# A change to a kernel

A Trainium2 kernel in raw Bass. Each change is traced through the code before it is run; then its result is given, and at the end why.

## The inputs

The reference program's inputs, by name, type and shape:

~~~text
x: float32 [4096, 128]
adj: float32 [4096, 4096]
L0_gnn_W_proj: float32 [128, 128]
L0_gnn_b_proj: float32 [128]
L0_gnn_W_gcn: float32 [128, 128]
L0_gnn_b_gcn: float32 [128]
L0_ffn_Wg: float32 [8, 128]
L0_ffn_bg: float32 [8]
L0_ffn_W1: float32 [8, 512, 128]
L0_ffn_b1: float32 [8, 512]
L0_ffn_W2: float32 [8, 128, 512]
L0_ffn_b2: float32 [8, 128]
~~~

## The kernel

This version passes the check below. Parts that the changes do not touch are left out, as marked.

~~~python
import numpy as np
import concourse.bass as bass
from concourse import mybir
from contextlib import ExitStack
P = 128
IW = 512
CK = 4
WS = 128.0
WX = 16.0
ROW = 130
TS = 256
def gnn_moe_layer(nc, x, adj_tiles, adj_rows, w_proj, b_proj, w_gcn, b_gcn,
                  w_gate, b_gate, w1, b1, w2, b2, out):
    fp32, bf16, fp16, i32 = mybir.dt.float32, mybir.dt.bfloat16, mybir.dt.float16, mybir.dt.int32
    ALU, ACT, AX = mybir.AluOpType, mybir.ActivationFunctionType, mybir.AxisListType
    N, D = x.shape
    C = N // P
    TOPK = 350
    EPS = 1e-5
    E, H = b2.shape[0], w1.shape[2]
    HB = H // P
    NB = N // IW
    NK = C // CK
    NBUF = 4
    R = 4
    SEG = P // R
    STEPS = 15
    SUB = IW // P
    PIECES = [(0, CK), (CK, 3 * CK), (3 * CK, C)]
    XG = 4
    Q = 2 * SUB
# ... lines 32 to 45 stand in the diff
    NCH = NB * NK
    ORDER = list(range(1, NB // 2 + 1)) + [0] + list(range(NB // 2 + 1, NB))
    START = [19, 27, 35, 43, 47, 51, 58, 65]
    POOLED = 4
    AT_ADD, AT_NORM, AT_TURN, AT_COPY, AT_GATE = 1, 2, 3, 3, 4
    AT_CHOOSE, AT_SECOND, AT_EXP, AT_PLACE, AT_PROB, AT_ASSIGN = 4, 5, 5, 6, 6, 6
    LATER = [2] * POOLED + [0] * (NB - POOLED)
    OUT = 1
    FIX = NK + OUT + 2
    STEP0 = FIX + 7
    TIE = STEP0 + STEPS
    FFN = NCH + 1
    END = START[-1] + AT_ASSIGN + 1
    FIRST = START[SIX - 1] + LATER[SIX - 1] + AT_ASSIGN + 1
    NOWHERE = 1 << 20
    xs = nc.dram_tensor("routed_rows", (E * RS + TS, ROW), fp32).ap()
    ys = nc.dram_tensor("expert_rows", (2 * N, D), fp32).ap()
    ctx = ExitStack()
    with ctx:
        ctx.enter_context(nc.allow_low_precision(reason="counts of at most 128 are exact"))
        def sb(name, shape, dt=fp32):
            return ctx.enter_context(nc.sbuf_tensor(name, shape, dt))
        def sem(name):
            return ctx.enter_context(nc.semaphore(name))
        xres = sb("xres", [P, C, D])
        g_sb = sb("g_sb", [P, C, D])
        feat_t = sb("feat_t", [P, N])
        w1h, w1l = sb("w1h", [P, E, H], fp16), sb("w1l", [P, E, H], fp16)
        w2h, w2l = sb("w2h", [P, E, HB, D], fp16), sb("w2l", [P, E, HB, D], fp16)
        wstage = sb("wstage", [P, 4, PW])
        abuf = sb("abuf", [P, NBUF, CK, IW])
        tbuf = sb("tbuf", [P, NBUF, CK, IW])
        marks = sb("marks", [P, 2, CK, IW], bf16)
        aug = sb("aug", [P, 2, 2, SUB, ROW])
        xnt = sb("xnt", [P, IW])
        t_flat = tbuf[:, :, :, :].rearrange("p a b c -> p (a b c)")
        xnorm_t = feat_t
# ... lines 83 to 97 stand in the diff
                 for v in (nrm[:, :, :].rearrange("p c d -> p (c d)"), xnt[:, :],
                           aug_flat[:, 2 * IW:3 * IW], aug_flat[:, 3 * IW:4 * IW])]
        ones_f = sb("ones_f", [P, P])
        ones_bf = sb("ones_bf", [P, P], bf16)
        before = sb("before", [P, P], bf16)
        same_row = sb("same_row", [P, P], bf16)
        before_row = sb("before_row", [P, P], bf16)
        ones_h = sb("ones_h", [P, P], fp16)
        wp_sb = sb("wp_sb", [P, D])
        wg_sb = sb("wg_sb", [P, D])
        bp_sb = sb("bp_sb", [P, 1])
        bg_sb = sb("bg_sb", [P, 1])
        gate_w = sb("gate_w", [P, E])
        gate_b = sb("gate_b", [P, E])
        b1_sb = sb("b1_sb", [P, E * HB])
        b1_f = sb("b1_f", [E * HB, P])
        b1_h = sb("b1_h", [E * HB, 2, P], fp16)
        b2_f = sb("b2_f", [2, E, D])
        b2_h = sb("b2_h", [2, E, D], fp16)
        b2_hl = sb("b2_hl", [P, E, D], fp16)
        pidx = sb("pidx", [P, 1], i32)
# ... lines 119 to 125 left out
        rowid = sb("rowid", [P, C], i32)
# ... lines 127 to 136 left out
        redo_i = sb("redo_i", [1, 1], i32)
        nflag = sb("nflag", [1, 1])
        nrounds = sb("nrounds", [1, 1], i32)
        top = sb("top", [1, 8])
        ids = sb("ids", [1, 8], i32)
# ... lines 142 to 147 left out
        bits = sb("bits", [P, STEPS, 4], i32)
        thr = sb("thr", [P, 1])
        cand = sb("cand", [P, 4], i32)
# ... lines 151 to 154 left out
        fixrow = sb("fixrow", [P, D])
# ... lines 156 to 161 left out
        eidx_i = sb("eidx_i", [P, SUB, E], i32)
# ... lines 163 to 167 left out
        dest = sb("dest", [P, 2, C], i32)
        place = sb("place", [P, Q, E])
        slots = sb("slots", [P, 2, Q], i32)
        base = sb("base", [P, E])
        base_i = sb("base_i", [P, E], i32)
        pad = sb("pad", [P, 2, ROW])
        tnum_i = sb("tnum_i", [1, NTA, E], i32)
        tnum = sb("tnum", [1, NTA, E])
        table = wstage[0:1, :, :].rearrange("o (k x) w -> o k (x w)", k=2).rearrange("o k (t e) -> o k t e", e=E)
        past = table[:, 0, 0:NTA, :]
        jump = table[:, 1, 0:NTA, :]
        tiles = sb("tiles", [1, E])
        tiles_i = sb("tiles_i", [1, E], i32)
# ... lines 181 to 184 left out
        first_e = sb("first_e", [1, N1], i32)
        first_r = sb("first_r", [1, N1], i32)
        tile_e = sb("tile_e", [1, NTA])
        tile_ei = sb("tile_ei", [1, NTA], i32)
        tile_r = sb("tile_r", [1, NTA])
        tile_ri = sb("tile_ri", [1, NTA], i32)
        pad_i = sb("pad_i", [1, E], i32)
        bank = [ctx.enter_context(nc.psum_tensor(f"bank{i}", [P, 512], fp32)) for i in range(8)]
        ps_feat, ps_cnt = bank[0:2], bank[2:4]
        ps_x2, ps_xn = bank[4], bank[5]
        class Space:
            def __init__(self, x2, xn, small):
                self.x2, self.xn = x2, xn
                self.gate = small[:, 0:SUB * E]
                self.place = small[:, 64:64 + Q * E].rearrange("p (q e) -> p q e", e=E)
                self.total = small[:, 64 + Q * E:64 + Q * E + E]
        in_stream, in_tiles = Space(ps_x2, ps_xn, bank[6]), Space(bank[5], bank[7], bank[7])
        def space(i):
            return in_tiles if i == NB - 1 else in_stream
        ps_ncand = bank[7][:, 0:4]
        ps_tie = bank[7][:, 8:10]
        ps_flag = bank[7][:, 16:18]
# ... lines 207 to 213 stand in the diff
        s_x = [sem(f"s_xpiece{i}") for i in range(len(PIECES))]
        s_w = sem("s_w")
        s_small = sem("s_small")
        s_wst = [sem(f"s_wst{i}") for i in range(4)]
        s_fold = sem("s_fold")
        s_whi = sem("s_whi")
        s_split = sem("s_split")
        s_b1t = sem("s_b1t")
        s_b1 = sem("s_b1")
        s_b1row = sem("s_b1row")
        s_one = sem("s_one")
        s_const = sem("s_const")
        s_ident = sem("s_ident")
        s_pool = sem("s_pool")
        s_dve = sem("s_dve")
        s_xn1 = sem("s_xn1")
        s_tr = sem("s_tr")
        s_trc = sem("s_trc")
# ... lines 232 to 255 left out
        s_spare = sem("s_spare")
# ... lines 257 to 281 left out
                self.cut = sem("s_cut" + v)
                self.ax = sem("s_ax" + v)
                self.r3 = sem("s_r3" + v)
                self.score = sem("s_score" + v)
                self.df = sem("s_df" + v)
                self.ex = sem("s_ex" + v)
                self.oh = sem("s_oh" + v)
                self.meta = sem("s_meta" + v)
                self.r4 = sem("s_r4" + v)
                self.sl = sem("s_sl" + v)
                self.scat = [sem(f"s_scat{i}" + v) for i in range(2)]
        early, general = RoundSems("_early"), RoundSems("_general")
        routed, rerouted = RouteSems(""), RouteSems("_again")
        fixed_early = sem("s_fixed_early")
        s_padb = sem("s_padb")
        s_padr = sem("s_padr")
        s_first = sem("s_first")
# ... lines 299 to 306 stand in the diff
        s_y = sem("s_y")
        s_yo = sem("s_yo")
        s_sc = [sem(f"s_sc{i}") for i in range(NX)]
        s_yl = [sem(f"s_yl{i}") for i in range(NK)]
        s_sum = sem("s_sum")
        s_out = sem("s_out")
        def fetch_rows(eng, f, r):
            eng.wait_ge(f.ids, r + 1)
            eng.sem_inc(s_spare, 1)
            for q in range(R):
                row = eng.value_load(ids[0:1, q:q + 1], min_val=0, max_val=N - 1)
                eng.dma_start(rowval[q * SEG:(q + 1) * SEG, :], adj_rows[bass.ds(row, 1), :]
                              .rearrange("o (s f) -> s (o f)", s=SEG)).then_inc(f.rows, 16)
        def load_experts(nc, eng, table_e, t, n):
            return nc.values_load_multi_w_load_instructions(
                table_e[0:1, bass.ds(t, n)], engines=[eng.engine], min_val=0, max_val=E - 1,
                skip_runtime_bounds_check_because="an expert is min(count, E - 1) of nonnegative counts")[1]
        def read_redo(eng):
            eng.wait_ge(s_redo, 1)
            eng.sem_inc(s_spare, 1)
            return eng.value_load(redo_i[0:1, 0:1], min_val=0, max_val=N)
        def read_rounds(eng):
            eng.wait_ge(s_nr, 1)
            eng.sem_inc(s_spare, 1)
            return eng.value_load(nrounds[0:1, 0:1], min_val=1, max_val=N // R)
        def norm_scale(eng, link, c0, n, fused=True):
# ... lines 333 to 337 left out
            eng.tensor_scalar(vr, vr, 1.0 / D, EPS, ALU.mult, ALU.add)
# ... lines 339 to 344 left out
            link(eng.tensor_scalar(rs.bitcast(i32), vr.bitcast(i32), -0.5, float(0x5F3759DF), ALU.mult, ALU.add))
            link(eng.tensor_scalar(vr, vr, -0.5, None, ALU.mult))
            for step in range(3):
                link(eng.tensor_tensor(tp, rs, rs, ALU.mult))
                link(eng.tensor_tensor(tp, tp, vr, ALU.mult))
                if fused:
                    last = eng.scalar_tensor_tensor(rs, tp, 1.5, rs, ALU.add, ALU.mult)
                else:
                    link(eng.tensor_scalar(tp, tp, 1.5, None, ALU.add))
                    last = eng.tensor_tensor(rs, rs, tp, ALU.mult)
                if step < 2:
                    link(last)
            return last
        block = ctx.enter_context(nc.Block())
        @block.sync
        def _(sp):
# ... lines 361 to 374 left out
            sp.dma_start(xs[E * RS:E * RS + TS, :].rearrange("(s p) w -> p s w", p=P), pad[:, :, :]
                         ).then_inc(s_pads, 16)
            redo = read_redo(sp)
            with sp.If(redo > 0):
                sp.wait_ge(routed.xn, NB - 1)
                sp.dma_start(xres[:, :, :], x.rearrange("(c p) d -> p c d", p=P)).then_inc(s_xre, 16)
                sp.wait_ge(s_key, 1)
                sp.dma_start(keyrow.rearrange("o (p t) -> o p t", p=P),
                             key[:, :].rearrange("p (o t) -> p o t", o=1)).then_inc(s_keyrow, 16)
                rounds = read_rounds(sp)
                with sp.Fori(0, rounds) as r:
                    fetch_rows(sp, general, r)
                sp.wait_ge(rerouted.scat[0], NB // 2 * Q * 16)
                sp.wait_ge(rerouted.scat[1], (NB // 2 - 1) * Q * 16)
                sp.wait_ge(s_first, 2)
            def pad_rows():
                sp.wait_ge(s_padr, 1)
                for e in range(E):
                    row = sp.value_load(pad_i[0:1, e:e + 1], min_val=0, max_val=E * RS - TS)
                    sp.dma_start(xs[bass.ds(row, TS), :].rearrange("(p s) w -> p s w", p=P), pad[:, :, :]
# ... lines 395 to 401 stand in the diff
            for i in range(2):
                sp.wait_ge(routed.scat[i], SIX // 2 * Q * 16)
            sp.wait_ge(s_first, 1)
            sp.sem_inc(s_spare, 1)
# ... lines 406 to 412 stand in the diff
            sp.wait_ge(s_pads, 16 * (E + 1))
            for i in range(2):
# ... lines 415 to 438 stand in the diff
                             ).then_inc(s_yl[g], 16)
            sp.wait_ge(s_out, NK * 16)
        @block.gpsimd
        def _(pool):
            links = [0]
            def link(ins):
                links[0] += 1
                ins.then_inc(s_pool, 1)
                pool.wait_ge(s_pool, links[0])
            link(pool.memset(ident[:, :], 0.0))
            pool.affine_select(out=ident[:, :], in_=ident[:, :], compare_op=ALU.not_equal, fill=1.0, base=0,
                               pattern=[[-1, P]], channel_multiplier=1).then_inc(s_ident, 1)
            pool.dma_start(b1_sb[:, :], b1).then_inc(s_small, 16)
            pool.dma_start(gate_w[:, :], w_gate).then_inc(s_small, 16)
            pool.dma_start(gate_b[:, :], b_gate.rearrange("(o e) -> o e", o=1).to_broadcast([P, E])).then_inc(s_small, 16)
            for i in range(2):
                pool.dma_start(b2_f[i:i + 1, :, :], b2.rearrange("(o e) d -> o e d", o=1)).then_inc(s_small, 16)
            w_in = [w1.rearrange("p e h -> p (e h)"), w2.rearrange("p e b d -> p (e b d)")]
            def load_weights(i):
                if i >= 4:
                    pool.wait_ge(s_split, i - 3)
                pool.dma_start(wstage[:, i % 4, :], w_in[1 - i // NPC][:, i % NPC * PW:(i % NPC + 1) * PW]
                               ).then_inc(s_wst[i % 4], 16)
            pool.wait_ge(s_xn1, NK)
            for i in range(4):
                load_weights(i)
            pool.memset(ones_bf[:, :], 1.0)
            pool.memset(ones_f[:, :], 1.0)
            pool.wait_ge(s_ident, 1)
            link(pool.tensor_scalar(fold[:, :], ident[:, :], WX, 0.0, ALU.mult, ALU.add))
            link(pool.affine_select(out=fold[:, :], in_=fold[:, :], compare_op=ALU.is_ge, fill=-WX, base=P - 2,
# ... lines 470 to 476 stand in the diff
            grid = [[-SEG, R], [0, SEG]]
            link(pool.affine_select(out=same_row[:, :].rearrange("p (r s) -> p r s", r=R),
                                    in_=ones_bf[:, :].rearrange("p (r s) -> p r s", r=R),
                                    compare_op=ALU.is_ge, fill=0.0, base=0, pattern=grid, channel_multiplier=1))
            link(pool.affine_select(out=same_row[:, :].rearrange("p (r s) -> p r s", r=R),
                                    in_=same_row[:, :].rearrange("p (r s) -> p r s", r=R),
                                    compare_op=ALU.is_ge, fill=0.0, base=SEG - 1, pattern=[[SEG, R], [0, SEG]],
                                    channel_multiplier=-1))
            link(pool.tensor_tensor(before_row[:, :], before[:, :], same_row[:, :], ALU.mult))
            pool.iota(rowid[:, :], [[P, C]], base=1, channel_multiplier=1)
            pool.iota(dest[:, :, :].rearrange("p k (g c) -> p k g c", c=CK), [[CK, 2], [2 * IW, NK], [1, CK]], base=0,
                      channel_multiplier=2 * CK)
            pool.iota(eidx_i[:, :, :], [[0, SUB], [-1, E]], base=E, channel_multiplier=0)
            pool.iota(base_i[:, :], [[RS, E]], base=0, channel_multiplier=0)
            pool.iota(tnum_i[:, :, :], [[1, NTA], [0, E]], base=0, channel_multiplier=0)
            link(pool.iota(pidx[:, :], [[0, 1]], base=0, channel_multiplier=1))
            for b in range(STEPS):
# ... lines 494 to 500 left out
            pool.memset(pad[:, :, D:D + 1].bitcast(i32), NOWHERE).then_inc(s_padb, 1)
# ... lines 502 to 518 left out
            def unit_column():
                pool.wait_ge(s_gp, NK)
                row = aug[:, :, :, :, 0:D].bitcast(fp16)
                pool.memset(row[:, :, :, :, 2 * D - 1:2 * D], 0.0)
                pool.memset(row[:, :, :, :, D - 1:D], 1.0).then_inc(s_one, 1)
            def bias_row():
                pool.wait_ge(s_b1, 2)
                pool.wait_ge(s_split, 2 * NPC)
                for v, dst in enumerate((w1h, w1l)):
                    pool.dma_start(dst[P - 1:P, :, :].rearrange("o e (b p) -> o (e b) p", p=P),
                                   b1_h[:, v, :].rearrange("r (o p) -> r o p", o=1)).then_inc(s_b1row, 16)
            def scatter(i, rs):
# ... lines 531 to 533 left out
                for k in range(2):
                    for cc in range(SUB):
                        pool.indirect_dma_start(
                            xs, bass.IndirectOffsetOnAxis(ap=slots[:, i % 2, k * SUB + cc:k * SUB + cc + 1], axis=0),
                            aug[:, i % 2, k, cc, :], None).then_inc(rs.scat[i % 2], 16)
            def scale(i, b, rs):
                pool.wait_ge(rs.st, i + 1)
                norm_scale(pool, link, b * SUB, SUB, fused=False).then_inc(rs.ns, 1)
            unit_column()
            for i in range(8, 2 * NPC):
                load_weights(i)
            bias_row()
            for i, b in enumerate(ORDER):
                if i < POOLED:
                    scale(i, b, routed)
                if i:
                    scatter(i - 1, routed)
            redo = read_redo(pool)
# ... lines 552 to 572 stand in the diff
            def link(ins):
                chain[1] += 1
                ins.then_inc(chain[0], 1)
                dve.wait_ge(chain[0], chain[1])
            def normal_group(g):
                if g >= XG:
                    dve.wait_ge(s_tr, g - XG + 1)
                for c in range(g * CK, (g + 1) * CK):
                    ins = dve.tensor_scalar(xnorm[g % XG][:, c % CK, :], xres[:, c, :], mean[:, c:c + 1],
                                            rstd[:, c:c + 1], ALU.subtract, ALU.mult)
                ins.then_inc(s_xn1, 1)
            for i, (c0, c1) in enumerate(PIECES):
                dve.wait_ge(s_x[i], 16)
                for c in range(c0, c1):
                    last = dve.bn_stats(stats[:, c, :], xres[:, c, :])
                link(last)
                link(norm_scale(dve, link, c0, c1 - c0))
# ... lines 590 to 598 left out
            def pick_rows(f, r, row):
                links[0] = 0
                rlink(f, r, dve.max(top[:, :], row))
                dve.tensor_scalar(ids[:, :], top[:, :], -1.0, 0.0, ALU.add, ALU.max).then_inc(f.ids, 1)
                dve.scalar_tensor_tensor(row, row, top[:, R - 1:R], row, ALU.is_lt, ALU.mult)
# ... lines 604 to 608 left out
            def count_candidates(f, r, b):
                rlink(f, r, dve.tensor_tensor(cand[:, :], bits[:, b, :], thr[:, :].bitcast(i32).to_broadcast([P, 4]),
# ... lines 611 to 613 left out
                for k in range(1, 4):
                    last = dve.tensor_scalar(rowbf[:, k, :], rowval[:, :], cand[:, k:k + 1].bitcast(fp32), None,
                                             ALU.is_ge, ALU.add, accum_out=ncand[:, k:k + 1])
                last.then_inc(f.part, 1)
# ... lines 618 to 640 left out
            def write_features(f, r):
                dve.wait_ge(f.fix, r + 1)
                dve.sem_inc(s_spare, 1)
                rows = [dve.value_load(ids[0:1, q:q + 1], min_val=0, max_val=N - 1) for q in range(R)]
                for q in range(R):
                    rlink(f, r, dve.tensor_copy(feat_t[:, bass.ds(rows[q], 1)], fixed[:, q:q + 1]))
# ... lines 647 to 655 left out
            def add_features(i, b, rs, scale=False):
# ... lines 657 to 662 left out
                for cc in range(SUB):
                    last = dve.bn_stats(stats[:, b * SUB + cc, :], xres[:, b * SUB + cc, :])
                if scale:
                    link(last)
                    last = norm_scale(dve, link, b * SUB, SUB)
                last.then_inc(rs.ns if scale else rs.st, 1)
            def normalise(i, b, rs):
# ... lines 670 to 673 left out
                for cc in range(SUB):
                    c = b * SUB + cc
                    last = dve.tensor_scalar(nrm[:, cc, :], xres[:, c, :], mean[:, c:c + 1],
                                             rstd[:, c:c + 1], ALU.subtract, ALU.mult)
                last.then_inc(rs.xn, 1)
            def cut_rows(i, rs):
# ... lines 680 to 682 left out
                if i == 0:
                    dve.wait_ge(s_one, 2)
                dve.wait_ge(rs.xn, i + 1)
                row = aug[:, q, 0, :, 0:D].bitcast(fp16)
                dve.tensor_copy(row[:, :, 0:D - 1], nrm[:, :, 0:D - 1]).then_inc(rs.cut, 1)
                dve.wait_ge(rs.cut, 2 * i + 1)
                dve.tensor_tensor(row[:, :, D:2 * D - 1], nrm[:, :, 0:D - 1], row[:, :, 0:D - 1], ALU.subtract
# ... lines 690 to 704 left out
            def probabilities(i, b, rs):
                q = i % 2
                for k in range(2):
                    dve.tensor_copy(aug[:, q, k, :, D].bitcast(i32), dest[:, k, b * SUB:(b + 1) * SUB])
# ... lines 709 to 712 left out
                dve.tensor_copy(aug[:, q, 0, :, D + 1], p1[:, :])
                dve.tensor_tensor(aug[:, q, 1, :, D + 1], ex[:, :], p1[:, :], ALU.mult).then_inc(rs.meta, 1)
# ... lines 715 to 728 left out
            def mark_positive(n):
                ib, k = n // NK, n % NK
                mark, bits_in = marks[:, ib % 2, :, :], abuf[:, n % NBUF, :, :].bitcast(i32)
# ... lines 732 to 744 left out
            def split_piece(i):
                j = i % NPC
                if i < NPC:
                    hi, lo = w2h[:, j, :, :].rearrange("p b d -> p (b d)"), w2l[:, j, :, :].rearrange("p b d -> p (b d)")
                    src = wstage[:, i % 4, :]
                    dve.wait_ge(s_wst[i % 4], (i // 4 + 1) * 16)
                    dve.tensor_scalar(hi, src, WS, None, ALU.mult).then_inc(s_whi, 1)
                    dve.wait_ge(s_whi, i + 1)
                    dve.scalar_tensor_tensor(lo, src, WS, hi, ALU.mult, ALU.subtract).then_inc(s_split, 1)
                else:
                    dve.wait_ge(s_fold, j + 1)
                    dve.tensor_copy(w1h[:, j, :], bank[4 + j % 2][:, :]).then_inc(s_whi, 1)
                    dve.wait_ge(s_whi, i + 1)
                    dve.tensor_tensor(w1l[:, j, :], bank[4 + j % 2][:, :], w1h[:, j, :], ALU.subtract
                                      ).then_inc(s_split, 1)
            def split_bias():
                dve.wait_ge(s_b1t, 1)
                link(dve.tensor_scalar(b1_f[:, :], bank[7][0:E * HB, 0:P], WX, None, ALU.mult))
# ... lines 763 to 776 left out
            TT = [1, NTA, E]
            def find_tiles(expert, row, last):
# ... lines 779 to 784 left out
                link(dve.scalar_tensor_tensor(tile_r[:, :], tnum[:, :, 0], float(TS), tile_r[:, :], ALU.mult, ALU.add))
                if last:
# ... lines 787 to 789 left out
                return dve.tensor_scalar(row[:, :], tile_r[:, 0:n], float(E * RS), None, ALU.min)
            def count_tiles(shift):
                link(dve.tensor_tensor(tiles[:, :], base[0:1, :], base_i[0:1, :], ALU.subtract))
                link(dve.tensor_scalar(tiles_i[:, :], tiles[:, :], 1.0 / TS, shift, ALU.mult, ALU.add))
                link(dve.tensor_copy(tiles[:, :], tiles_i[:, :]))
            def first_tiles():
                count_tiles(-0.5 + 0.5 / TS)
                link(dve.tensor_tensor_scan(ends[:, :], ones_f[0:1, 0:E], tiles[:, :], 0.0, ALU.mult, ALU.add))
                link(dve.tensor_tensor(used[:, 0:E], tiles[:, :], ends[:, :], ALU.subtract))
                link(dve.tensor_scalar(used[:, 0:E], used[:, 0:E], float(N1), 0.0, ALU.add, ALU.max))
                link(dve.tensor_tensor(used[:, 0:E], used[:, 0:E], tiles[:, :], ALU.min))
                dve.memset(used[:, E:E + 1], 0.0)
                link(dve.tensor_scalar(skip[:, :], tiles[:, :], -float(TS), float(RS), ALU.mult, ALU.add))
                find_tiles(first_e, first_r, False).then_inc(s_first, 1)
            def last_tiles():
                dve.tensor_copy(pad_i[:, :], base[0:1, :]).then_inc(s_padr, 1)
                count_tiles(0.5 - 0.5 / TS)
                link(dve.tensor_scalar(skip[:, :], tiles[:, :], -float(TS), float(RS), ALU.mult, ALU.add))
                link(dve.scalar_tensor_tensor(skip[:, :], used[:, 1:E + 1], float(TS), skip[:, :], ALU.mult, ALU.add))
                link(dve.tensor_tensor(tiles[:, :], tiles[:, :], used[:, 0:E], ALU.subtract))
                link(dve.tensor_tensor_scan(ends[:, :], ones_f[0:1, 0:E], tiles[:, :], 0.0, ALU.mult, ALU.add))
                dve.tensor_scalar(used_0[:, :], used[:, 0:1], float(TS), -float(N1 * TS), ALU.mult, ALU.add)
                link(dve.tensor_scalar(ends[:, :], ends[:, :], float(N1), None, ALU.add))
                find_tiles(tile_ei, tile_ri, True).then_inc(s_tab, 1)
            def route_steps(n):
                for i, b in enumerate(ORDER):
                    if n == START[i] + AT_ADD:
                        add_features(i, b, routed, scale=(i >= POOLED))
# ... lines 818 to 872 left out
            with dve.If(redo > 0):
# ... lines 874 to 885 left out
                with dve.Fori(0, rounds) as r:
# ... lines 887 to 890 left out
                        raise_threshold(general, r, b)
                    count_ties(general, r)
                    mask_rows(general, r)
                    rows_turned(general, r)
                    write_features(general, r)
                dve.memset(tmp[:, :], 0.0).then_inc(s_fixed, 1)
                dve.wait_ge(s_fixed, 1)
                dve.wait_ge(s_xre, 16)
                for i, b in enumerate(ORDER[:NB - 1]):
                    add_features(i, b, rerouted, scale=True)
                    normalise(i, b, rerouted)
                    cut_rows(i, rerouted)
                    choose(i, b, rerouted)
                    choose_second(i, b, rerouted)
                    probabilities(i, b, rerouted)
                    assign(i, rerouted)
                first_tiles()
# ... lines 908 to 918 stand in the diff
                    dve.wait_ge(s_relu, t * 2 + half + 1)
# ... lines 920 to 937 stand in the diff
                link(dve.tensor_tensor(xb, xb, yin[:, g, 0, :, :], ALU.add))
                dve.tensor_tensor(xb, xb, yin[:, g, 1, :, :], ALU.add).then_inc(s_sum, 1)
        @block.scalar
        def _(act):
            act.dma_start(bp_sb[:, :], b_proj.rearrange("(p o) -> p o", o=1)).then_inc(s_w, 16)
            act.dma_start(wp_sb[:, :], w_proj).then_inc(s_w, 16)
            act.dma_start(wg_sb[:, :], w_gcn).then_inc(s_w, 16)
            act.dma_start(bg_sb[:, :], b_gcn.rearrange("(p o) -> p o", o=1)).then_inc(s_w, 16)
            act.wait_ge(s_ident, 1)
            act.activation(ex[:, 0:1], ident[:, 0:1], ACT.Tanh)
            def square_chunk(n):
                act.wait_ge(s_a[n % NBUF], (n // NBUF + 1) * 16)
                if n >= NBUF:
                    act.wait_ge(s_pe, n - NBUF + 1)
                act.activation(tbuf[:, n % NBUF, :, :], abuf[:, n % NBUF, :, :], ACT.Square).then_inc(s_sq, 1)
            def tanh_chunk(n):
                act.wait_ge(s_sq, n + 1)
# ... lines 955 to 959 left out
            def projected_out(g):
# ... lines 961 to 963 left out
                act.activation(h2t[:, g % 2, :], bank[6 + g % 2][:, :], ACT.Tanh, bias=bp_sb[:, 0:1]).then_inc(s_h2, 1)
# ... lines 965 to 984 left out
            def copy_norm(i, rs):
# ... lines 986 to 991 left out
                act.activation(aug[:, q, 1, :, 0:D], aug[:, q, 0, :, 0:D], ACT.Copy).then_inc(rs.ax, 1)
# ... lines 993 to 1035 left out
            with act.If(redo > 0):
                rounds = read_rounds(act)
                with act.Fori(0, rounds) as r:
                    tanh_rows(general, r)
                    features_out(general, r)
                    relu_rows(general, r)
                for i in range(NB - 1):
                    copy_norm(i, rerouted)
                    exp_diff(i, rerouted)
            def relu_h(t, q, fresh=False):
                if not fresh:
                    act.wait_ge(s_y, t - 1)
                for half in range(2):
                    act.wait_ge(s_h, t * 2 + half + 1)
                    act.activation(hh[:, q, half * 2:half * 2 + 2, :].rearrange("p h s -> p (h s)"),
                                   ps_h(q, half)[:, :], ACT.Relu).then_inc(s_relu, 1)
            def y_out(t, u):
# ... lines 1053 to 1070 stand in the diff
                act.dma_start(out[g * IW:(g + 1) * IW, :].rearrange("(c p) d -> p c d", p=P),
                              xres[:, g * CK:(g + 1) * CK, :]).then_inc(s_out, 16)
        @block.tensor
        def _(pe):
            def transposes(src, dst, done):
                for cc in range(CK):
                    last = pe.transpose(dst[:, cc * P:(cc + 1) * P], src(cc), ident[:, :])
                last.then_inc(done, 1)
            pe.wait_ge(s_ident, 1)
            def turn_group(g):
                pe.wait_ge(s_xn1, g + 1)
                if g >= 2:
                    pe.wait_ge(s_trc, g - 1)
                transposes(lambda cc: xnorm[g % XG][:, cc, :], [ps_x2, ps_xn][g % 2], s_tr)
            def project(g):
                pe.wait_ge(s_trc, g + 1)
                if g >= 2:
                    pe.wait_ge(s_h2, g - 1)
                pe.matmul(bank[6 + g % 2][:, :], wp_sb[:, :], xnorm_t[:, g * IW:(g + 1) * IW],
                          start=True, stop=True).then_inc(s_proj, 1)
            def gcn(g):
# ... lines 1092 to 1094 left out
                for cc in range(CK):
                    last = pe.matmul(ps_feat[1][:, cc * P:(cc + 1) * P], h2t[:, g % 2, cc * P:(cc + 1) * P],
                                     wg_sb[:, :], start=True, stop=True)
                last.then_inc(s_gp, 1)
# ... lines 1099 to 1112 left out
            def turn_rows(f, r):
                pe.wait_ge(f.keep, r + 1)
                pe.transpose(ps_rowt, rowgt[:, :], ident[:, :]).then_inc(f.rt, 1)
            def row_features(f, r, cs=range(C)):
                pe.wait_ge(f.rtc, r + 1)
                for c in cs:
                    last = pe.matmul(ps_fixrow, row_t[:, c::SEG], g_sb[:, c, :], start=(c == 0), stop=(c == C - 1))
                if cs[-1] == C - 1:
                    last.then_inc(f.fmm, 1)
            def turn_features(f, r):
                pe.wait_ge(f.frow, r + 1)
                pe.transpose(ps_fixt, fixrow[:, :], ident[:, :]).then_inc(f.ft, 1)
# ... lines 1125 to 1133 left out
            def gate(i, rs):
# ... lines 1135 to 1137 left out
                for cc in range(SUB):
                    dst = space(i).gate[:, cc * E:(cc + 1) * E]
                    last = pe.matmul(dst, xnt[:, cc * P:(cc + 1) * P], gate_w[:, :], start=True, stop=True)
                last.then_inc(rs.r3, 1)
            def places(i, rs):
# ... lines 1143 to 1150 left out
                for j in range(Q):
                    last = pe.matmul(ps_total, ones_bf[:, :], oh[:, j, :], start=(j == 0), stop=(j == Q - 1))
                last.then_inc(rs.r4, 1)
            def chunk_features(n):
# ... lines 1155 to 1160 left out
                for cc in range(CK):
# ... lines 1162 to 1165 left out
                    last = pe.matmul(ps_feat[ib % 2][:, :], g_sb[:, c, :], tbuf[:, buf, cc, :],
                                     start=(c == 0), stop=(c == C - 1))
                last.then_inc(s_pe, 1)
            def block_counts(ib):
# ... lines 1170 to 1174 left out
                for s in range(SUB):
                    last = pe.matmul(ps_cnt[ib % 2][:, s:s + 1], marks[:, ib % 2, 0, s * P:(s + 1) * P],
                                     ones_bf[:, 0:1], start=True, stop=True)
                last.then_inc(s_pc, 1)
# ... lines 1179 to 1193 left out
            for n in range(FFN):
# ... lines 1195 to 1222 left out
                if n == NK + 1:
                    pe.wait_ge(s_small, 80)
                    pe.transpose(bank[7][0:E * HB, 0:P], b1_sb[:, :], ident[:, :]).then_inc(s_b1t, 1)
                for j in range(NPC):
                    i = NPC + j
                    if n == WAT[i] - 1:
                        if j == 0:
                            pe.wait_ge(s_one, 1)
# ... lines 1231 to 1234 left out
                        pe.matmul(bank[4 + j % 2][:, :], fold[:, :], wstage[:, i % 4, :], start=True, stop=True
                                  ).then_inc(s_fold, 1)
            redo = read_redo(pe)
            with pe.If(redo > 0):
                rounds = read_rounds(pe)
                with pe.Fori(0, rounds) as r:
                    for b in range(STEPS):
                        total_candidates(general, r, b)
                    total_ties(general, r)
                    turn_rows(general, r)
                    row_features(general, r)
                    turn_features(general, r)
                pe.wait_ge(s_fixed, 1)
                for i, b in enumerate(ORDER[:NB - 1]):
                    features_back(i, b, rerouted)
                    normal_transpose(i, rerouted)
                    gate(i, rerouted)
                    places(i, rerouted)
                pe.wait_ge(s_first, 2)
# ... lines 1254 to 1278 stand in the diff
                if not fresh:
                    pe.wait_ge(s_yo, t)
                for s in range(2):
                    pe.matmul(ps_y[:, s * D:(s + 1) * D], ones_h[:, :],
                              b2_hl[:, bass.ds(e, 1), :].rearrange("p o d -> p (o d)"),
                              start=(s == 0), stop=False, skip_group_check=True)
                for hb in range(HB):
                    if hb % 2 == 0:
                        pe.wait_ge(s_hs, t * 2 + hb // 2 + 1)
                    hi = w2h[:, bass.ds(e, 1), hb, :].rearrange("p o d -> p (o d)")
                    lo = w2l[:, bass.ds(e, 1), hb, :].rearrange("p o d -> p (o d)")
                    for s in range(2):
                        dst = ps_y[:, s * D:(s + 1) * D]
                        hs, ls = hh[:, q, hb, s * P:(s + 1) * P], hl[:, q, hb, s * P:(s + 1) * P]
                        pe.matmul(dst, hs, hi, start=False, stop=False, skip_group_check=True)
# ... lines 1294 to 1328 stand in the diff
    a = {k: np.asarray(v) for k, v in inputs.items()}
    adj = a["adj"]
    N = adj.shape[0]
    C = N // P
    w1, w2, b1 = a["L0_ffn_W1"], a["L0_ffn_W2"], a["L0_ffn_b1"]
    E, H, D = w1.shape
    laid = {
        "x": a["x"],
        "adj_tiles": adj.reshape(N // IW, IW, C // CK, CK, P).transpose(0, 2, 4, 3, 1),
        "adj_rows": adj,
        "w_proj": a["L0_gnn_W_proj"], "b_proj": a["L0_gnn_b_proj"],
        "w_gcn": a["L0_gnn_W_gcn"], "b_gcn": a["L0_gnn_b_gcn"],
        "w_gate": a["L0_ffn_Wg"].T, "b_gate": a["L0_ffn_bg"],
        "w1": w1.transpose(2, 0, 1),
        "b1": b1.reshape(E * (H // P), P).T,
        "w2": w2.reshape(E, D, H // P, P).transpose(3, 0, 2, 1),
        "b2": a["L0_ffn_b2"],
# ... lines 1346 to 1356 left out
~~~

## The check

Each version is built for the chip and then run in the instruction-level simulator with its race detector on. The run must end, and the outputs must be finite and agree with the reference within bounds. A version can fail by a data race, a semaphore race, a deadlock, NaN or inf, wrong values, a read of memory that it has not written, or a refusal by the build. The simulator fills memory that was never written with NaN and refuses most reads of bytes that still belong to an earlier tile.

## Change 1, to the kernel above

~~~diff
--- before.py
+++ after.py
@@ -32,14 +32,11 @@
     RS = N + TS
     NT = 2 * N // TS + E - 1
     NX = 8
-    F0 = 23
-    NG = (NT - F0) // NX
     SIX = NB - 2
     N1 = (2 * SIX * IW - E * (TS - 1) + TS - 1) // TS
-    AHEAD = 2
     PADS = 12
     LAST_SCATTER = 5
-    NTA = NT + AHEAD
+    NTA = NT
     PW = 512
     NPC = E * H // PW
     WAT = [1 + i for i in range(2 * NPC)]
@@ -83,15 +80,14 @@
         aug_flat = aug[:, :, :, :, :].rearrange("p a b c d -> p (a b c d)")
         h2t = aug_flat[:, 0:2 * IW].rearrange("p (a i) -> p a i", a=2)
         a_flat = abuf[:, :, :, :].rearrange("p a b c -> p (a b c)")
-        xld = a_flat[:, 0:NX * 2 * ROW].rearrange("p (n s w) -> p n s w", n=NX, s=2)
+        xhl = a_flat[:, 0:NX * TS].bitcast(fp16).rearrange("p (n v s) -> p n v s", n=NX, v=2)
+        xmeta = a_flat[:, 2048:2048 + NX * 4].rearrange("p (n s w) -> p n s w", n=NX, s=2)
         ysb = a_flat[:, 2560:2560 + NX * TS].rearrange("p (n s d) -> p n s d", n=NX, s=2)
         yin = t_flat.rearrange("p (g k c d) -> p g k c d", g=NK, k=2, d=D)
         t_half = t_flat[:, 0:2560].bitcast(fp16)
         hh = t_half[:, 0:2 * HB * TS].rearrange("p (q h s) -> p q h s", q=2, h=HB)
         hl = t_half[:, 2 * HB * TS:4 * HB * TS].rearrange("p (q h s) -> p q h s", q=2, h=HB)
-        xhl = t_half[:, 4 * HB * TS:4 * HB * TS + 4 * TS].rearrange("p (q v s) -> p q v s", q=2, v=2)
         ident = sb("ident", [P, P])
-        ident_h = sb("ident_h", [P, P], fp16)
         fold = sb("fold", [P, P])
         nrm = sb("nrm", [P, SUB, D])
         xnorm = [v.rearrange("p (c d) -> p c d", d=D)
@@ -207,7 +203,6 @@
         ps_rowt = bank[7][:, 128:256]
         ps_fixrow = bank[7][0:R, 256:256 + D]
         ps_fixt = bank[7][:, 384:384 + P]
-        ps_xt = bank[4][:, 0:TS].bitcast(fp16)
         ps_y = bank[6][:, 0:2 * D]
         def ps_h(q, half):
             return bank[q + 2 * half]
@@ -299,8 +294,6 @@
         s_tab = sem("s_tab")
         s_pads = sem("s_pads")
         s_xl = [sem(f"s_xl{i}") for i in range(NX)]
-        s_xp = sem("s_xp")
-        s_xc = sem("s_xc")
         s_h = sem("s_h")
         s_relu = sem("s_relu")
         s_hs = sem("s_hs")
@@ -395,7 +388,9 @@
                                  ).then_inc(s_pads, 16)
             def load_tile(t, u, table_r=tile_ri):
                 row = sp.value_load(table_r[0:1, bass.ds(t, 1)], min_val=0, max_val=E * RS)
-                sp.dma_start(xld[:, u, :, :], xs[bass.ds(row, TS), :].rearrange("(p s) w -> p s w", p=P)
+                sp.dma_start(xhl[:, u, :, :], xs[bass.ds(row, TS), 0:D].bitcast(fp16), transpose=True
+                             ).then_inc(s_xl[u], 16)
+                sp.dma_start(xmeta[:, u, :, :], xs[bass.ds(row, TS), D:ROW].rearrange("(s p) w -> p s w", p=P)
                              ).then_inc(s_xl[u], 16)
             sp.wait_ge(s_sq, NCH)
             sp.wait_ge(s_raw, NCH)
@@ -406,7 +401,6 @@
             for t in range(N1):
                 if t >= NX:
                     sp.wait_ge(s_sc[t % NX], t // NX * 32)
-                    sp.sem_inc(s_spare, 1)
                 load_tile(t, t % NX, first_r)
                 if t == PADS:
                     pad_rows()
@@ -415,24 +409,13 @@
                 sp.wait_ge(routed.scat[i], NB // 2 * Q * 16)
             sp.wait_ge(s_tab, 1)
             sp.sem_inc(s_spare, 1)
-            for t in range(N1, F0):
-                sp.wait_ge(s_sc[t % NX], t // NX * 32)
-                sp.sem_inc(s_spare, 1)
-                load_tile(t, t % NX)
-            with sp.Fori(0, NG) as g:
-                for j in range(NX):
-                    t = F0 + j
-                    sp.wait_ge(s_sc[t % NX], g * 32 + t // NX * 32)
-                    sp.sem_inc(s_spare, 1)
-                    load_tile(g * NX + t, t % NX)
-            for t in range(NT, NTA):
+            for t in range(N1, NT):
                 sp.wait_ge(s_sc[t % NX], t // NX * 32)
                 load_tile(t, t % NX)
             for u in range(NX):
                 sp.wait_ge(s_sc[u], ((NT - 1 - u) // NX + 1) * 32)
-            sp.wait_ge(s_h, (NT + 1) * 2)
+            sp.wait_ge(s_h, NT * 2)
             sp.wait_ge(s_hs, NT * 2)
-            sp.wait_ge(s_xc, NTA)
             for g in range(NK):
                 sp.dma_start(yin[:, g, :, :, :],
                              ys[g * 2 * IW:(g + 1) * 2 * IW, :].rearrange("(p k c) d -> p k c d", p=P, k=2)
@@ -470,7 +453,7 @@
                                     pattern=[[0, P]], channel_multiplier=-1))
             link(pool.affine_select(out=fold[:, :], in_=fold[:, :], compare_op=ALU.not_equal, fill=0.0,
                                     base=-2 * (P - 1), pattern=[[1, P]], channel_multiplier=1))
-            pool.tensor_copy(ident_h[:, :], ident[:, :]).then_inc(s_one, 1)
+            pool.sem_inc(s_one, 1)
             link(pool.memset(ones_h[:, :], WX))
             link(pool.affine_select(out=before[:, :], in_=ones_bf[:, :], compare_op=ALU.is_ge, fill=0.0, base=-1,
                                     pattern=[[1, P]], channel_multiplier=-1))
@@ -552,21 +535,16 @@
             with pool.If(redo > 0):
                 for i in range(NB - 1):
                     scatter(i, rerouted)
-            def store_tile(t, u, loop=True):
+            def store_tile(t, u):
                 pool.wait_ge(s_yo, t + 1)
-                if loop:
-                    pool.sem_inc(s_spare, 1)
                 for s in range(2):
                     pool.indirect_dma_start(
-                        ys, bass.IndirectOffsetOnAxis(ap=xld[:, u, s, D:D + 1].bitcast(i32), axis=0),
+                        ys, bass.IndirectOffsetOnAxis(ap=xmeta[:, u, s, 0:1].bitcast(i32), axis=0),
                         ysb[:, u, s, :], None, bounds_check=2 * N - 1, oob_is_err=False).then_inc(s_sc[u], 16)
-            for t in range(F0):
-                store_tile(t, t % NX, loop=False)
+            for t in range(NT):
+                store_tile(t, t % NX)
                 if t == LAST_SCATTER:
                     scatter(NB - 1, routed)
-            with pool.Fori(0, NG) as g:
-                for j in range(NX):
-                    store_tile(g * NX + F0 + j, (F0 + j) % NX)
         @block.vector
         def _(dve):
             chain = [s_dve, 0]
@@ -908,11 +886,6 @@
                 dve.wait_ge(rerouted.scat[0], NB // 2 * Q * 16)
                 dve.wait_ge(rerouted.scat[1], (NB // 2 - 1) * Q * 16)
                 chain[:] = before_if
-            def copy_x(t, q, fresh=False):
-                dve.wait_ge(s_xp, t + 1)
-                if not fresh:
-                    dve.wait_ge(s_h, (t - 1) * 2)
-                dve.tensor_copy(xhl[:, q, :, :].rearrange("p v s -> p (v s)"), ps_xt).then_inc(s_xc, 1)
             def cut_h(t, q):
                 for half in range(2):
                     hb = slice(half * 2, half * 2 + 2)
@@ -920,18 +893,11 @@
                     dve.scalar_tensor_tensor(hl[:, q, hb, :].rearrange("p h s -> p (h s)"), ps_h(q, half)[:, :],
                                              0.0, hh[:, q, hb, :].rearrange("p h s -> p (h s)"),
                                              ALU.max, ALU.subtract).then_inc(s_hs, 1)
-            copy_x(0, 0, fresh=True)
-            copy_x(1, 1, fresh=True)
-            for t in range(F0):
+            for t in range(NT):
                 cut_h(t, t % 2)
-                copy_x(t + 2, t % 2)
                 route_steps(FFN + t)
                 if FFN + t == END:
                     last_tiles()
-            with dve.Fori(0, (NT - F0) // 2) as g:
-                for j in range(2):
-                    cut_h(g * 2 + F0 + j, (F0 + j) % 2)
-                    copy_x(g * 2 + F0 + 2 + j, (F0 + j) % 2)
             for g in range(NK):
                 xb = xres[:, g * CK:(g + 1) * CK, :]
                 dve.wait_ge(s_yl[g], 16)
@@ -1053,18 +1019,13 @@
                 act.wait_ge(s_y, t + 1)
                 for s in range(2):
                     last = act.activation(ysb[:, u, s, :], ps_y[:, s * D:(s + 1) * D], ACT.Copy,
-                                          scale=xld[:, u, s, D + 1:D + 2])
+                                          scale=xmeta[:, u, s, 1:2])
                 last.then_inc(s_yo, 1)
-            for t in range(F0):
+            for t in range(NT):
                 relu_h(t, t % 2, fresh=t < 2)
                 if t:
                     y_out(t - 1, (t - 1) % NX)
                 route_steps(FFN + t)
-            with act.Fori(0, NG) as g:
-                for j in range(NX):
-                    t = F0 + j
-                    relu_h(g * NX + t, t % 2)
-                    y_out(g * NX + t - 1, (t - 1) % NX)
             y_out(NT - 1, (NT - 1) % NX)
             for g in range(NK):
                 act.wait_ge(s_sum, g + 1)
@@ -1254,25 +1215,18 @@
             pe.wait_ge(s_split, 2 * NPC)
             pe.wait_ge(s_b1row, 32)
             pe.wait_ge(s_first, 1)
-            def turn_x(t, u, fresh=False):
-                if not fresh:
-                    pe.wait_ge(s_xc, t)
-                for v in range(2):
-                    for s in range(2):
-                        last = pe.transpose(ps_xt[:, (v * 2 + s) * P:(v * 2 + s + 1) * P],
-                                            xld[:, u, s, 0:D].bitcast(fp16)[:, v * D:(v + 1) * D], ident_h[:, :])
-                last.then_inc(s_xp, 1)
             def layer1(t, q, e, fresh=False):
-                pe.wait_ge(s_xc, t + 1)
+                u = t % NX
+                pe.wait_ge(s_xl[u], (t // NX + 1) * 32)
                 for hb in range(HB):
                     if not fresh and hb % 2 == 0:
                         pe.wait_ge(s_hs, (t - 2) * 2 + hb // 2 + 1)
                     dst = ps_h(q, hb // 2)[:, hb % 2 * TS:(hb % 2 + 1) * TS]
                     hi = w1h[:, bass.ds(e, 1), hb * P:(hb + 1) * P].rearrange("p o h -> p (o h)")
                     lo = w1l[:, bass.ds(e, 1), hb * P:(hb + 1) * P].rearrange("p o h -> p (o h)")
-                    pe.matmul(dst, hi, xhl[:, q, 0, :], start=True, stop=False)
-                    pe.matmul(dst, hi, xhl[:, q, 1, :], start=False, stop=False)
-                    last = pe.matmul(dst, lo, xhl[:, q, 0, :], start=False, stop=True)
+                    pe.matmul(dst, hi, xhl[:, u, 0, :], start=True, stop=False)
+                    pe.matmul(dst, hi, xhl[:, u, 1, :], start=False, stop=False)
+                    last = pe.matmul(dst, lo, xhl[:, u, 0, :], start=False, stop=True)
                     if hb % 2:
                         last.then_inc(s_h, 1)
             def layer2(t, q, e, fresh=False):
@@ -1294,35 +1248,21 @@
                         pe.matmul(dst, hs, lo, start=False, stop=False, skip_group_check=True)
                         last = pe.matmul(dst, ls, hi, start=False, stop=(hb == HB - 1), skip_group_check=True)
                 last.then_inc(s_y, 1)
-            for t in range(2):
-                pe.wait_ge(s_xl[t], 16)
-                turn_x(t, t, fresh=t == 0)
             experts = load_experts(nc, pe, first_e, 0, NX)
+            k0 = 0
             layer1(0, 0, experts[0], fresh=True)
-            for t in range(F0):
+            for t in range(NT):
                 route_steps(FFN + t)
-                pe.wait_ge(s_xl[(t + 2) % NX], ((t + 2) // NX + 1) * 16)
-                turn_x(t + 2, (t + 2) % NX)
                 if t + 1 == N1:
                     pe.wait_ge(s_tab, 1)
                     pe.sem_inc(s_spare, 1)
-                    experts = experts[-1:] + load_experts(nc, pe, tile_ei, N1, F0 + 1 - N1)
+                if t + 1 < NT and (t + 1 == N1 or (t + 1) % NX == 0):
+                    table_e, end = (first_e, N1) if t + 1 < N1 else (tile_ei, NT)
+                    experts = experts[-1:] + load_experts(nc, pe, table_e, t + 1, min(NX - (t + 1) % NX, end - t - 1))
                     k0 = t
-                elif (t + 1) % NX == 0:
-                    experts = experts[-1:] + load_experts(nc, pe, first_e, t + 1, min(NX, N1 - t - 1))
-                    k0 = t
-                elif t == 0:
-                    k0 = 0
-                layer1(t + 1, (t + 1) % 2, experts[t + 1 - k0], fresh=t < 1)
+                if t + 1 < NT:
+                    layer1(t + 1, (t + 1) % 2, experts[t + 1 - k0], fresh=t < 1)
                 layer2(t, t % 2, experts[t - k0], fresh=t < 1)
-            with pe.Fori(0, NG) as g:
-                experts = load_experts(nc, pe, tile_ei, g * NX + F0, NX + 1)
-                for j in range(NX):
-                    t = F0 + j
-                    pe.wait_ge(s_xl[(t + 2) % NX], g * 16 + ((t + 2) // NX + 1) * 16)
-                    turn_x(g * NX + t + 2, (t + 2) % NX)
-                    layer1(g * NX + t + 1, (t + 1) % 2, experts[j + 1])
-                    layer2(g * NX + t, t % 2, experts[j])
 def kernel(**inputs):
     import concourse.bacc as bacc
     from concourse.bass_utils import run_bass_kernel_spmd
~~~

### Trace

1. Hunks in order.
 - Constants: F0, NG and AHEAD go; NTA = NT.
 - Views: xld goes; xhl moves from tbuf to abuf floats 0.. with NX slots; xmeta is at abuf 2048..; ident_h, ps_xt (bank 4), s_xp and s_xc go.
 - SP: load_tile becomes a transposing DMA plus a small DMA, both on s_xl[u]. The Fori is unrolled and the end waits change.
 - Pool: the ident_h copy becomes sem_inc(s_one); store_tile uses xmeta and its loop is unrolled.
 - DVE: copy_x goes and its loop is unrolled. ACT: the scale comes from xmeta and its loop is unrolled.
 - PE: turn_x goes; layer1 waits on s_xl and reads xhl[:, u]; expert loading is regrouped.

2. Sizes. START has 8 entries, so NB=8, N=4096, C=32, NK=8 and NCH=64. The old `NG = (NT - F0) // NX` fits E=8: NT=32+7=39, NG=2. N1=(6144-2040+255)//256=17. `hb = slice(half*2, half*2+2)` over two halves gives HB=4. abuf holds 4·4·512=8192 floats. xhl takes 8·256=2048 floats, or 4096 fp16 = 8·2·256. xmeta takes 2048..2080, and ysb 2560..4608. There is no overlap. Little SBUF is added and ident_h is freed.

3. Does the transpose put the right numbers in place? A routed row is 128 fp32, or 256 fp16: hi in 0..127 and lo in 128..255 (`row[:, :, D:2 * D - 1]`). The source is [256, 256] fp16 with a pitch of 260 elements. The destination is [128, 2, 256], with column v·128+d going to partition d, block v. The removed PE transposes cut the columns by `v * D:(v + 1) * D`, the same split. The element is 2 bytes, the sizes are multiples of 16, the destination is SBUF, the queue is SP, and each slot starts at a multiple of 1024 bytes in abuf. These meet the DMA-transpose constraints in the Trainium skill's "DMA: Bandwidth & Descriptors". Whether the builder accepts the folded 3-D destination and a register-held source row is not stated there; this remains a build risk.

4. Row order. The old load used `(p s)`, so row 2p+s sat in block s. Now xhl column j is row j, and layer2 takes `s * P:(s + 1) * P`, so output partition p of block s is row s·128+p. The xmeta load is `"(s p) w -> p s w"`, the same row. The scale and the scatter index therefore match ysb.

5. Semaphore s_xl: two DMAs give 32 per tile. Tile 0 waits for 32, tile 8 for 64, and tile 38 (u=6, 38//8=4) for 160. Can a later load fill the count early? Load t+8 waits for `s_sc[u] >= (t+8)//8*32`, which means the store of tile t has landed. That store follows s_yo, s_y and layer2(t), and layer1(t) with its full wait stands before those on PE. Only full totals are waited on, so finishing order inside the pair does not matter.

6. WAR on the slots: xhl[u] is last read by layer1(t), and xmeta[u] by ACT's y_out(t) and the Pool store. All precede the s_sc total that SP awaits. ysb[u] is rewritten after s_y for tile t+8, which passes through s_xl and so through the same s_sc wait. The first writes into abuf still stand behind `s_sq >= NCH` and `s_raw >= NCH`.

7. The transposing DMAs of this change all issue from SP, and no ACT or Pool transposing DMA is printed. Two-stream corruption does not arise from the printed lines.

8. Removed PE waits on s_xc: these also ordered PE after DVE's stream. layer1(0) writes banks 0 and 2; layer1(1) writes banks 1 and 3. The earlier users are ps_feat and ps_cnt. PE now has s_first, s_redo (read_redo) and s_xl, the last behind s_raw. Is block 7's count in bank 3 read before layer1(1)? The flag total behind redo should need every block's count, but the lines are left out. Bank 1 holds block 7's features; START[7]=65=FFN, and route_steps(65) stands before layer1(1) on PE. If it calls features_back there, PE waits for the copied-out features. That body is also left out. No printed line shows a conflict; this remains the second risk.

9. Steady banks: layer1(2) is not fresh and waits `s_hs >= 1`, then 2. DVE's cut raises these after its own read, behind s_relu. layer2(0) writes bank 6 after s_hs, which DVE raises in cut_h(0) after its streaming loop, including assign for i=6 at n=64. Bank 4 now has no FFN user.

10. Does `pool.sem_inc(s_one, 1)` fire before fold is complete? A sequencer increment alone is not a completion signal, as the Trainium skill's PSUM page says of a trailing nop. Here the preceding `link(pool.affine_select(out=fold...` ends with `pool.wait_ge(s_pool, links[0])`, so fold is finished first. The second increment comes with the memset in unit_column, later in Pool's order, so the DVE wait for 2 still means both.

11. Expert indices. t=0..6 use the first eight with k0=0. At t=7, 8 are loaded from entry 8 and k0=7. At t=15, min(8, 1)=1 and k0=15. At t=16, s_tab is awaited, then min(7, 22)=7 gives 17..23. At t=23, 8 are loaded. At t=31, min(8, 7)=7 gives 32..38. At t=38, `experts[7]` of 8 is used and no layer1 follows. The largest list is 9, as in the old loop.

12. Progress. END=72 is t=7, so last_tiles runs after cut_h(7), which needs tiles only up to 7. SP's pad_rows at t=12 and PE's s_tab wait at t=16 come later. Pool's last scatter follows store 5, and assign for i=7 is at n=71, t=6. No cycle appears. route_steps for n above 72 matches no printed step.

13. Ending. s_h reaches 39·2=78, equal to the new wait, and s_hs reaches 78. The s_sc totals for u=0..6 are 5·32 and for u=7 4·32, as `(NT - 1 - u) // NX + 1` gives. xhl no longer lies in tbuf, so yin needs no s_xc. hh and hl are read by layer2, which precedes the final s_sc totals.

14. Spare increments: the unrolled SP waits drop sem_inc(s_spare), but value_load reads tables ordered by s_first and s_tab, where the increment stays. The s_sc wait stands in program order before both DMAs. tile_ri and tile_ei now need entries only to 38.

15. Weighing: no printed line gives a fault. The riskiest new access is the transposing load into xhl[:, u], ordered by `pe.wait_ge(s_xl[u], (t // NX + 1) * 32)` and guarded for reuse by SP's s_sc wait. What remains is a build refusal of that transpose form, then a bank 1 or 3 conflict through the lost s_xc. The forecast is a pass.

Verdict before the run: it passes the check (chance of passing: 69 in 100).

### Result

The version failed with a data race.

~~~text
PsumBankConflict: PSUM bank conflict (core 0): PE WRITE(bank6) and the earlier DVE READ(bank6) both use PSUM bank 6, partitions 0-31, and nothing orders them: the earlier instruction is DVE instruction #675 and engine PE is only synchronized with DVE instructions through #664.
Prior Instruction I-3664 : DVE TensorTensor out=[dt.float32@base_set:[[8, 128], [1, 8]]] in=[dt.float32@base_set:[[8, 128], [1, 8]], dt.float32@bank6_set+128:[[512, 128], [1, 8]]] op=AluOpType.add  update:S[s_sl]++1
Current Instruction I-7399 :  PE Matmult out=[dt.float32@bank6_set:[[512, 128], [1, 128]]] in=[dt.float16@b2_hl_set:R[PE_tmp_7397][[1024, 128], [1, 128]], dt.float16@ones_h_set:[[128, 128], [1, 128]]] start_tensor_calc=True stop_tensor_calc=False tile_size=(128, 128) tile_position=(0, 0) 
~~~

## Trying a fix

The current instruction is PE's `b2_hl` matmul with `ones_h`, the first write of `ps_y` in bank 6. The earlier one, DVE #675, adds eight floats at bank 6 offset 128 = 64 + Q * E, which is `in_stream.total`. It is likely `assign` for i=6, at n = 58 + 6 = 64. `s_first` comes earlier, at FIRST = 58, and PE knows DVE only through #664. `layer2(0)` is fresh, so it skips `s_yo`; its `s_hs` wait stands inside the hb loop, after this bias matmul. The removed `pe.wait_ge(s_xc, t + 1)` in `layer1` had ordered PE after `copy_x(0)`, behind DVE's streaming loop. While `ps_y` and `in_stream.total` share bank 6, a repair needs a DVE completion past `assign` before the bias matmul. The first `s_hs` increment supplies it with a known count; increments of `s_sl` per tile block are not printed.

~~~diff
--- before.py
+++ after.py
@@ -1233,4 +1233,6 @@
                 if not fresh:
                     pe.wait_ge(s_yo, t)
+                else:
+                    pe.wait_ge(s_hs, 1)
                 for s in range(2):
                     pe.matmul(ps_y[:, s * D:(s + 1) * D], ones_h[:, :],
~~~

`cut_h(0)` raises `s_hs` after DVE's streaming loop, so every read of bank 6 precedes the bias matmul. It needs only `layer1(0)` and the relu, both ahead of this wait, so no cycle or changed count arises. The first writes of banks 0 to 3 precede the reported matmul on PE and drew no refusal. A hidden fault in later tiles, or wrong values from the transposing load, remains the main risk; a pass is more likely. Chance of passing: 73 in 100.

The patched version passed the check.

The run confirms that the bank 6 report is gone and that the transposing load, xmeta and unrolled loops pass with this patch; the patched version was not run on a chip. It cures the fault: the first bias matmuls now follow a DVE completion. It gives up only the chance of those two matmuls running before `cut_h(0)`'s first result, which the hb loop awaited anyway. Placing the last read at `assign` for i=6 rests on left-out lines.

## Why change 1 failed

The deciding rule: a PE write and a DVE read of one PSUM bank in the same quadrant of 32 partitions need an order, even where another wait stands a few instructions later. Before the change, `pe.wait_ge(s_xc, t + 1)` in `layer1` gave that order, since `copy_x(0, ...)` stood after DVE's streaming loop. `s_xl` follows SP's loads, and the SP waits before the first of them do not include DVE's last bank 6 read.

A run on a chip could also go wrong: the Trainium skill's PSUM page reports `PSUM_COLLISION` and wrong read data when such accesses overlap. The second bias matmul also overwrites column 128.

The trace in hindsight. Step 9 went wrong: "layer2(0) writes bank 6 after s_hs, which DVE raises in cut_h(0) after its streaming loop". It took the wait inside `for hb in range(HB)` as covering the whole function. The two matmuls with `ones_h` and `b2_hl` come first, and at t = 0 nothing in `layer2` precedes them but the skipped `s_yo` wait.

Step 8 had noticed that the `s_xc` waits ordered PE after DVE's stream, yet tested only banks 0 to 3. `Space` and its argument `bank[6]` show that columns 0 to 31 and 64 to 135 hold the gate, place and total results. START[6] + AT_ASSIGN = 64 puts their last stream use right before FFN = 65.

Step 15's "no printed line gives a fault" falls with this. Its other risk did not appear: the build took the transposing load. The bank 1 or 3 conflict feared in step 8 is not reported, and the patched version keeps those banks.

To carry over. When a change drops a cross-engine wait, list every PSUM bank and buffer that the waiting engine accesses afterwards, and find what still orders those accesses against the other engines' conflicting ones. A wait inside a loop does not cover instructions placed before the loop, such as a first-tile bias matmul.
